# A change to a kernel

A Trainium2 kernel in Tile for eight cores. Each change is traced through the code before it is run; then its result is given, and at the end why.

## The inputs

From the reference program:

~~~python
kernel_name = 'mk_conv_seq_d2_conv_nchw192_914bc8'
~~~

The reference program's inputs, by name, type and shape, before any split over the cores:

~~~text
x: bfloat16 [8, 192, 64, 64]
L0_conv_ln_w: bfloat16 [192]
L0_conv_ln_b: bfloat16 [192]
L0_conv_in_proj_w: bfloat16 [384, 192]
L0_conv_conv_w: bfloat16 [192, 1, 3, 3]
L0_conv_conv_b: bfloat16 [192]
L0_conv_x_proj_w: bfloat16 [4, 20, 192]
L0_conv_dt_proj_w: bfloat16 [4, 192, 12]
L0_conv_dt_proj_b: bfloat16 [4, 192]
L0_conv_A_log: bfloat16 [4, 192, 4]
L0_conv_Ds: bfloat16 [4, 192]
L0_conv_out_norm_w: bfloat16 [192]
L0_conv_out_norm_b: bfloat16 [192]
L0_conv_out_proj_w: bfloat16 [192, 192]
L1_conv_g_w: bfloat16 [96, 192]
L1_conv_g_b: bfloat16 [96]
L1_conv_theta_w: bfloat16 [96, 192]
L1_conv_theta_b: bfloat16 [96]
L1_conv_phi_w: bfloat16 [96, 192]
L1_conv_phi_b: bfloat16 [96]
L1_conv_W_w: bfloat16 [192, 96]
L1_conv_W_b: bfloat16 [192]
~~~

## The kernel

This version passes the check below. Parts that the changes do not touch are left out, as marked.

~~~python
from contextlib import ExitStack
import ml_dtypes
import numpy as np
from concourse import mybir
from concourse.kernels.custom_comms.mesh import tile_mesh_allgather_device
BF = mybir.dt.bfloat16
F32 = mybir.dt.float32
I32 = mybir.dt.int32
AF = mybir.ActivationFunctionType
OP = mybir.AluOpType
AX = mybir.AxisListType
ET = mybir.EngineType
SLOTS = [0, 2, 1, 3]
S_MAX, S_MIN = 1e36, 1e-25
def input_shard_spec():
    return {"x": (("core_a", "core_b", "hbm"), None, None, None)}
def _consts():
    c = {}
    c["ident"] = np.eye(128)
    c["ones"] = np.ones((128, 256)) / 192.0
    rep = np.zeros((128, 4, 128))
    for s in range(4):
# ... lines 23 to 59 left out
def kernel(tc, ins, outs):
# ... lines 61 to 63 left out
    W = {
# ... lines 65 to 70 left out
    P = top.enter_context(tc.sbuf_pool(name="pers", bufs=1))
    PS = top.enter_context(tc.psum_pool(name="psb", bufs=2))
    PB = top.enter_context(tc.psum_pool(name="pbp", bufs=1))
    PSY = top.enter_context(tc.psum_pool(name="psy", bufs=2))
    turn = {"n": 0, "of": 3}
    def big():
        turn["n"] += 1
        return (PB if turn["n"] % turn["of"] == 2 else PS).tile([128, 1024], F32, name="big", tag="big")
    cs_ = _consts()
    call = np.concatenate([cs_[k] for k in cs_], axis=1).astype(bf)
    ctile = P.tile([128, call.shape[1]], BF, name="consts")
    C = {}
# ... lines 83 to 92 left out
    uA = P.tile([128, 4096], BF, name="uA")
    uB = P.tile([128, 2048], BF, name="uB")
    xdbl = P.tile([128, 4096], BF, name="xdbl")
    zdram = nc.dram_tensor("zscratch", [6, 128, 1024], BF)
    wx = P.tile([128, 2, 128], BF, name="wx")
    wth = P.tile([128, 2, 96], BF, name="wth")
    wph = P.tile([128, 2, 96], BF, name="wph")
    wg = P.tile([128, 2, 96], BF, name="wg")
    wwT = P.tile([128, 192], BF, name="wwT")
    wdt = P.tile([128, 6, 4, 32], BF, name="wdt")
    V1 = P.tile([128, 56], F32, name="V1")
    Aneg = P.tile([128, 24], F32, name="Aneg")
    VA = P.tile([128, 2, 8], F32, name="VA")
    VAb = P.tile([128, 2, 8], BF, name="VAb")
    V3 = P.tile([96, 2], F32, name="V3")
    V3b = P.tile([96, 2], BF, name="V3b")
    eps = P.tile([128, 1], F32, name="eps")
    rbias = P.tile([128, 2], F32, name="rbias")
    ibias = P.tile([128, 2], F32, name="ibias")
    zbias = P.tile([128, 6], F32, name="zbias")
    dsum = P.tile([128, 2], F32, name="dsum")
    wow = P.tile([128, 6, 192], BF, name="wow")
    wob = P.tile([128, 6, 192], BF, name="wob")
    dselA = P.tile([128, 128], BF, name="dselA")
    dselB = P.tile([128, 2, 64], BF, name="dselB")
    def full_mm(os_, w, cs, rAs, rB, hs=(0, 1)):
        for o, rA in zip(os_, rAs):
            mm(o, w[:, 0, cs], rA, start=True, stop=False)
        for o, h in zip(os_, hs):
            hr = slice(64 * h, 64 * h + 64)
            mm(o, w[hr, 1, cs], rB[hr, :], start=False, stop=True)
    def halves(p):
        return [p[:, 0:512], p[:, 512:1024]]
    ysball = P.tile([128, 6144], BF, name="ysball")
    ysb = [ysball[:, 1024 * j : 1024 * j + 1024] for j in range(6)]
    xhA = [ysball[:, 2048 + 1024 * i : 3072 + 1024 * i].rearrange("p (h l) -> p h l", h=2) for i in range(4)]
    xhB_ = P.tile([128, 2048], BF, name="xhB")
    xhB = [xhB_[:, 512 * i : 512 * i + 512] for i in range(4)]
    win = P.tile([128, 2, 384], BF, name="win")
    xdram = nc.dram_tensor("xscratch", [2, 4, 4, 4096], BF)
    QB = top.enter_context(tc.sbuf_pool(name="bc", bufs=1))
    Bs = [QB.tile([128, 4096], BF, name=f"B{s}") for s in range(4)]
    Cs = [QB.tile([128, 4096], BF, name=f"C{s}") for s in range(4)]
    QD = top.enter_context(tc.sbuf_pool(name="dt", bufs=2))
# ... lines 137 to 139 left out
    def rowv(t):
        return t.rearrange("p (a h w) -> p h w a", a=2, w=32)
    def colv(t):
        return t.rearrange("p (a h b w) -> p b w a h", a=2, b=2, w=32)
    def order(t, s, c):
        par, q = (c // 4) ^ (s % 2), c % 4
        if s < 2:
            return t[:, 2048 * par + 512 * q : 2048 * par + 512 * q + 512]
        return colv(t)[:, par, 8 * q : 8 * q + 8]
    def xd(s, c):
        return order(xdbl[:], s, c)
    def bc_pe(s, w, c2, copy):
        p = big()
        for e in range(2):
            mm(p[:, 512 * e : 512 * e + 512], selbc[:, 2 * s + w, :], xd(s, 2 * c2 + e), start=True, stop=True)
        copy((Bs, Cs)[w][s][:, 1024 * c2 : 1024 * c2 + 1024], p[:])
    def to_dram(ss):
        for s in ss:
            k = SLOTS[s]
            src = (xdbl if s < 2 else xdV)[32 * k + 12 : 32 * k + 20, :]
            for f in range(2):
                a = f ^ (s % 2)
                nc.sync.dma_start(
                    out=xdram[:, s, :, 2048 * f : 2048 * f + 2048], in_=src[:, 2048 * a : 2048 * a + 2048]
                )
    def bc(s, w, g=None):
        for n in range(4):
            o, i = (Bs, Cs)[w][s][32 * n : 32 * n + 32, :], xdram[w, s, n : n + 1, :].to_broadcast([32, 4096])
            if g is not None:
                o, i = (t.rearrange("p (f l) -> p f l", f=2)[:, :, 1024 * g : 1024 * g + 1024] for t in (o, i))
            nc.sync.dma_start(out=o, in_=i)
    with tc.sbuf_pool(name="pre1", bufs=1) as Q1, tc.sbuf_pool(name="pre", bufs=2) as Q:
# ... lines 172 to 189 left out
        S2 = Q1.tile([8, 256], BF, name="S2")
# ... lines 191 to 203 left out
        cw_r = Q1.tile([128, 2, 9], BF, name="cw_r")
# ... lines 205 to 207 left out
        nc.sync.dma_start(out=cw_r[64:128, 1, :], in_=cw[128:192, :])
        nc.scalar.preload_act_table_set("natural_log_exp_and_others")
        nc.sync.dma_start(out=ctile[:, 384:], in_=cst[:, :])
        t_x = Q1.tile([128, 256], BF, name="t_x")
        t_dt = Q1.tile([128, 2, 4, 32], BF, name="t_dt")
        S1 = Q1.tile([56, 128], BF, name="S1")
        AL = Q1.tile([56, 128], BF, name="AL")
        cwf = Q1.tile([128, 2, 9], F32, name="cwf")
        padA = Q1.tile([128, 66, 66], BF, name="padA")
        padB = Q1.tile([128, 34, 66], BF, name="padB")
# ... lines 218 to 249 left out
        def tr(o, i):
            n = i.shape[0]
            nc.tensor.transpose(o, i, ident[0:n, 0:n])
        def small():
            return PSY.tile([128, 512], F32, name="sm", tag="y")
        def put(t, rows, dst, col, dup=nc.vector.tensor_copy, evac=nc.vector.tensor_copy):
            dup(t[0:rows, 192:256], t[0:rows, 128:192])
            pb = small()[:].bitcast(BF)
            tr(pb[:, 0:rows], t[0:rows, 0:128])
            tr(pb[:, 128 : 128 + rows], t[0:rows, 128:256])
            evac(
                dst[:, :, col : col + rows], pb[:, 0:256].rearrange("p (s m) -> p s m", s=2)[:, :, 0:rows]
            )
# ... lines 263 to 265 left out
        def M(i):
            p = big()
            full_mm(halves(p), ones, allm, [xAh[:, h, 512 * i : 512 * i + 512] for h in range(2)], xB[:, 512 * i : 512 * i + 512])
            mub[i] = Q.tile([128, 2, 512], BF, name="mub")
            nc.scalar.copy(mub[i][:].rearrange("p h c -> p (h c)"), p[:])
        def S(i):
            cA[i] = Q.tile([128, 2, 512], BF, name="cA", bufs=3)
            cB[i] = Q.tile([128, 512], BF, name="cB", bufs=3)
            sA[i] = Q.tile([128, 2, 512], BF, name="sA")
            sB[i] = Q.tile([128, 512], BF, name="sB")
            for h in range(2):
                hr = slice(64 * h, 64 * h + 64)
                nc.vector.tensor_tensor(cB[i][hr, :], xB[hr, 512 * i : 512 * i + 512], mub[i][hr, h, :], OP.subtract)
            nc.gpsimd.tensor_tensor(sB[i][:], cB[i][:], cB[i][:], OP.mult)
            nc.vector.tensor_tensor(cA[i][:], xAh[:, :, 512 * i : 512 * i + 512], mub[i][:], OP.subtract)
            nc.vector.tensor_tensor(sA[i][:], cA[i][:], cA[i][:], OP.mult)
        def V(i):
            p = big()
            full_mm(halves(p), ones, allm, [sA[i][:, 0, :], sA[i][:, 1, :]], sB[i])
            lv = Q.tile([128, 1024], F32, name="lv")
            rsd[i] = Q.tile([128, 2, 512], BF, name="rs")
            nc.scalar.activation(lv[:], p[:], AF.Ln, bias=eps[:])
            nc.scalar.activation(rsd[i][:].rearrange("p h c -> p (h c)"), lv[:], AF.Exp, scale=-0.5)
        def H(i):
            nc.vector.tensor_tensor(xhA[i], cA[i][:], rsd[i][:], OP.mult)
            for h in range(2):
                hr = slice(64 * h, 64 * h + 64)
                nc.vector.tensor_tensor(xhB[i][hr, :], cB[i][hr, :], rsd[i][hr, h, :], OP.mult)
        def I(i):
            pa = big()
# ... lines 296 to 311 left out
        def halo():
            pb = small()
            full_mm([pb[0:64, 0:64]], win, slice(128, 192), [xhA[0][:, 1, 0:64]], xhB[0][:, 0:64], (1,))
            full_mm([pb[64:128, 0:64]], win, slice(128, 192), [xhA[3][:, 0, 448:512]], xhB[3][:, 448:512], (0,))
            nc.vector.tensor_scalar(padB[0:64, 33, 1:65], pb[0:64, 0:64], ibias[0:64, 1:2], None, OP.add)
            nc.vector.tensor_scalar(padB[64:128, 0, 1:65], pb[64:128, 0:64], ibias[64:128, 1:2], None, OP.add)
        def vecs(r):
            nc.vector.tensor_copy(S2[0:r, 192:256], S2[0:r, 128:192])
            pb = small()[:].bitcast(BF)
            tr(pb[:, 0:r], S2[0:r, 0:128])
            tr(pb[:, 8 : 8 + r], S2[0:r, 128:256])
            nc.vector.tensor_copy(VAb[:, :, 0:r], pb[:, 0:16].rearrange("p (a b) -> p a b", a=2)[:, :, 0:r])
            nc.vector.tensor_copy(VA[:, :, 0:r], VAb[:, :, 0:r])
        def w_in(m, eng=nc.vector):
            if m < 2:
                put(t_in[m], 128, winr, 128 * m)
            else:
                put(t_in[m], 128, winr, 128 * m, nc.gpsimd.tensor_copy, nc.scalar.copy)
            ms = slice(128 * m, 128 * m + 128)
            for s in range(2):
                eng.tensor_scalar(win[:, s, ms], winr[:, s, ms], VA[:, s, 0:1], None, OP.mult)
        def b_in():
            p = small()
# ... lines 335 to 345 left out
        def w_zrep():
            t = wzrep
            for s in range(2):
                nc.gpsimd.tensor_copy(
                    t[:, s], winr[:, s, 192:384].rearrange("p (j d) -> p j d", j=6).unsqueeze(2).to_broadcast([128, 6, 4, 32])
                )
        def b_z():
            t = wzrep
            p = small()
            for j in range(6):
                mm(p[:, j : j + 1], t[:, 0, j].rearrange("p q d -> p (q d)"), VAb[:, 0, 1:2], start=j == 0, stop=False, skip_group_check=True)
            for j in range(6):
                mm(p[:, j : j + 1], t[0:64, 1, j].rearrange("p q d -> p (q d)"), VAb[0:64, 1, 1:2], start=False, stop=j == 5, skip_group_check=True)
            nc.scalar.copy(zbias[:], p[:, 0:6])
        def taps(a):
            for t9 in range(9):
                nc.gpsimd.tensor_scalar(diag[:, a, t9, :], ident[:], cwf[:, a, t9 : t9 + 1], None, OP.mult)
        def w_x():
            put(t_x, 128, wx, 0, nc.gpsimd.tensor_copy, nc.scalar.copy)
        def w_dt():
            pb = small()[:].bitcast(BF)
            tr(pb[:, 0:128], t_dt[:, 0, :, :].rearrange("p k r -> p (k r)"))
            tr(pb[:, 128:192], t_dt[0:64, 1, :, :].rearrange("p k r -> p (k r)"))
            for s, k in enumerate(SLOTS):
                rs = slice(32 * k, 32 * k + 32)
                nc.scalar.copy(wdt[rs, :, s, :], pb[rs, 0:192].rearrange("p (j d) -> p j d", j=6))
        def w_a():
            nc.gpsimd.tensor_copy(
                S1[32:56, :].rearrange("p (n d) -> p n d", n=4), AL[32:56, :].rearrange("p (d n) -> p n d", n=4)
            )
            pb = small()[:].bitcast(BF)
            tr(pb[:, 0:56], S1[:])
            nc.scalar.copy(V1[:], pb[:, 0:56])
            nc.scalar.activation(Aneg[:], V1[:, 32:56], AF.Exp)
            nc.vector.tensor_scalar(Aneg[:], Aneg[:], -1.0, -1.0e36, OP.mult, OP.max)
        def w_vec():
            pb = small()[:].bitcast(BF)
            tr(pb[0:96, 0:2], S3)
            nc.scalar.copy(V3b[:], pb[0:96, 0:2])
            nc.gpsimd.tensor_copy(V3[:], V3b[:])
            pb = small()[:].bitcast(BF)
            tr(pb[0:96, 0:128], t_w[:, 0, :])
            tr(pb[0:96, 128:192], t_w[0:64, 1, :])
            nc.scalar.copy(wwT[0:96, :], pb[0:96, 0:192])
        def w_q(m):
            put(t_q[m], 96, (wth, wph, wg)[m], 0, nc.gpsimd.tensor_copy, nc.scalar.copy)
        def w_rb():
            for a in range(2):
                p = small()
                if a == 0:
                    mm(p[:, 0:1], wwT[0:96, 0:128], V3b[:, 1:2], start=True, stop=True)
                else:
                    for h in range(2):
                        mm(p[64 * h : 64 * h + 64, 0:1], wwT[0:96, 128:192], V3b[:, 1:2], start=True, stop=True)
                nc.scalar.activation(rbias[:, a : a + 1], p[:, 0:1], AF.Identity, bias=VA[:, a, 3:4])
        def w_d():
            nc.vector.reduce_sum(dsum[:], VA[:, :, 4:8], axis=AX.X)
            nc.gpsimd.tensor_scalar(dselA[:], ident[:], dsum[:, 0:1], None, OP.mult)
            nc.gpsimd.tensor_scalar(dselB[:].rearrange("p h c -> p (h c)"), ident[:], dsum[:, 1:2], None, OP.mult)
        def w_copies():
            for a, rows in ((0, 128), (1, 64)):
                nc.gpsimd.tensor_copy(
                    wo_t[a][0:rows],
                    t_or[0:rows, a, :].rearrange("c (j d) -> c j d", j=6).unsqueeze(2).to_broadcast([rows, 6, 4, 32]),
                )
        def w_out(a):
# ... lines 412 to 417 left out
            for dst, v0 in ((wow, 0), (wob, 6)):
                nc.gpsimd.tensor_tensor(
                    dst[:, :, 128 * a : 128 * a + rows],
                    wo_s,
                    V1[:, v0 : v0 + 6].unsqueeze(2).to_broadcast([128, 6, rows]),
                    OP.mult,
                )
        def unrow(dst, r0, nr, v, a):
            nc.scalar.activation(
                dst[:].rearrange("p (a h w) -> p a h w", a=2, w=32)[:, :, r0 : r0 + nr, :],
                v.rearrange("p r (w a) -> p a r w", a=2),
                AF.Silu,
                bias=VA[:, a, 2:3],
            )
        def conv(a, c2, es=(0, 1)):
# ... lines 433 to 449 left out
        def conv_ew(eng, a, r0, nr):
            pad = (padA, padB)[a]
            acc = Q1.tile([128, nr, 64], F32, name=f"acc{a}{r0}")
            for t9 in range(9):
                dy, dx = divmod(t9, 3)
                w, v = cwf[:, a, t9 : t9 + 1], pad[:, r0 + dy : r0 + dy + nr, dx : dx + 64]
                if t9 == 0:
                    eng.tensor_scalar(acc[:], v, w, None, OP.mult)
                else:
                    eng.scalar_tensor_tensor(acc[:], v, w, acc[:], OP.mult, OP.add)
            return acc
        def silu_ew(a, r0, nr, acc):
            unrow((uA, uB)[a], r0, nr, acc[:], a)
# ... lines 463 to 475 left out
        def col_order(c2):
            for b in range(2):
                nc.vector.tensor_copy(
                    xdV[:].rearrange("p (b w a h) -> p b w a h", b=2, a=2, h=32)[:, b, :, :, 8 * c2 : 8 * c2 + 8],
                    colv(xdbl[:])[:, b, :, :, 8 * c2 : 8 * c2 + 8],
                )
# ... lines 482 to 493 left out
        M(2)
        b_in()
        H(0)
        V(1)
        S(2)
        I(0)
        M(3)
        nc.gpsimd.tensor_copy(cwf[:], cw_r[:])
        H(1)
        V(2)
        S(3)
        taps(0)
        I(1)
        H(2)
        V(3)
        I(2)
        H(3)
        vecs(8)
        w_a()
        I(3)
        halo()
        taps(1)
        w_copies()
        w_d()
        aA = conv_ew(nc.vector, 0, 40, 8)
        aB = conv_ew(nc.vector, 1, 16, 16)
        aA2 = conv_ew(nc.vector, 0, 56, 8)
        fill += [w_x, w_dt]
        conv(0, 0)
        fill += [lambda: w_in(2, nc.gpsimd), w_vec, lambda: (w_zrep(), w_q(0)), lambda: w_q(1), lambda: w_q(2)]
        fill += [lambda: w_out(0), lambda: w_out(1), w_rb, b_z]
        conv(1, 0)
        conv(0, 1)
        silu_ew(0, 40, 8, aA)
        xproj(0)
        conv(0, 2, (0,))
        silu_ew(1, 16, 16, aB)
        xproj(1)
        for w in range(2):
            for c2 in (0, 2):
                bc_pe(0, w, c2, nc.vector.tensor_copy)
        col_order(0)
        col_order(1)
        conv(0, 3, (0,))
        silu_ew(0, 56, 8, aA2)
        xproj(2)
        xproj(3)
        to_dram((0, 1))
        bc(0, 0, 1)
        bc(1, 0)
        bc(0, 1, 1)
        col_order(2)
        col_order(3)
    with tc.sbuf_pool(name="scan", bufs=2) as Q:
        dts, dtus = {}, {}
        units = []
        for j in range(6):
            for s in range(4):
                for n, g in enumerate((1, 0) if s % 2 else (0, 1)):
                    units.append((j, s, g, n))
        NU = len(units)
        NPE = 4
        def zgate(j):
            p = big()
            cs = slice(192 + 32 * j, 224 + 32 * j)
            for half in range(2):
                for c in range(2):
                    for q in range(4):
                        i, h = 2 * (q % 2) + c, q // 2
                        o = p[32 * q : 32 * q + 32, 512 * c : 512 * c + 512]
                        hr = slice(64 * h, 64 * h + 64)
                        if half == 0:
                            mm(o, win[:, 0, cs], xhA[i][:, h, :], start=True, stop=False)
                        else:
                            mm(o, win[hr, 1, cs], xhB[i][hr, :], start=False, stop=True)
            z = Q.tile([128, 2048], BF, name="cbd", bufs=1)
            t, zb = z[:, 0:1024], z[:, 1024:2048]
            nc.scalar.activation(zb, p[:], AF.Identity, bias=zbias[:, j : j + 1])
            nc.scalar.activation(t, zb, AF.Tanh, scale=0.5)
            nc.vector.scalar_tensor_tensor(t, t, 1.0, zb, OP.add, OP.mult)
            nc.sync.dma_start(out=zdram[j], in_=t)
        def soft(j, c2):
            if c2 == 0:
                dts[j] = QD.tile([128, 4096], BF, name="dt")
            p = big()
            for e in range(2):
                for s in range(4):
                    o = p[32 * s : 32 * s + 32, 512 * e : 512 * e + 512]
                    mm(o, wdt[:, j, s, :], xd(s, 2 * c2 + e), start=True, stop=True)
            nc.scalar.activation(
                dts[j][:, 1024 * c2 : 1024 * c2 + 1024], p[:], AF.Softplus, bias=V1[:, 12 + j : 13 + j]
            )
        def u_order(j, c2):
            p = big()
            for e in range(2):
                c = 2 * c2 + e
                q = c % 4
                for s in range(4):
                    o = p[32 * s : 32 * s + 32, 512 * e : 512 * e + 512]
                    par = (c // 4) ^ (s % 2)
                    if j < 4:
                        mm(o, ua[:, j, 0:32], order(uA[:], s, c), start=True, stop=True)
                    elif s < 2:
                        c0 = 1024 * par + 512 * (q % 2)
                        mm(o, ub[:, q // 2, j - 4, 0:32], uB[:, c0 : c0 + 512], start=True, stop=True)
                    else:
                        pv = o.rearrange("p (w a h) -> p w a h", a=2, h=32)
                        for hh in range(2):
                            mm(
                                pv[:, :, :, 16 * hh : 16 * hh + 16],
                                ub[:, hh, j - 4, 0:32],
                                colv(uB[:])[:, par, 8 * q : 8 * q + 8],
                                start=hh == 0,
                                stop=hh == 1,
                                skip_group_check=True,
                            )
            return p
        def u4(j, c2):
            if c2 == 0:
                dtus[j] = QD.tile([128, 4096], BF, name="dtu")
            nc.scalar.copy(dtus[j][:, 1024 * c2 : 1024 * c2 + 1024], u_order(j, c2)[:])
        def dtu0(c2):
            if c2 == 0:
                dtus[0] = QD.tile([128, 4096], BF, name="dtu")
            cs = slice(1024 * c2, 1024 * c2 + 1024)
            nc.vector.tensor_tensor(dtus[0][:, cs], u_order(0, c2)[:], dts[0][:, cs], OP.mult)
        def dtu(j, c2):
            cs = slice(1024 * c2, 1024 * c2 + 1024)
            nc.vector.tensor_tensor(dtus[j][:, cs], dtus[j][:, cs], dts[j][:, cs], OP.mult)
        bt, dr, at, bp, ht, cbd, yps = {}, {}, {}, {}, {}, {}, {}
        def load(u):
            j, s, g, n = units[u]
            bt[u] = Q.tile([128, 2, 1024], BF, name="b", bufs=5)
            todo = [(bt[u], dtus[j])]
            if u >= NPE:
                dr[u] = Q.tile([128, 2, 1024], BF, name="d", bufs=4)
                todo = [(dr[u], dts[j])] + todo
            for t, src in todo:
                src = src[32 * s : 32 * s + 32, :].rearrange("p (f l) -> p f l", f=2)[:, :, 1024 * g : 1024 * g + 1024]
                for m in range(4):
                    q = nc.gpsimd if u < 2 and m > 1 else nc.sync
                    q.dma_start(out=t[32 * m : 32 * m + 32, :, :], in_=src)
        def decay1(u):
            j, s, g, n = units[u]
            col = 6 * SLOTS[s] + j
            if u < NPE:
                dr[u] = Q.tile([128, 2, 1024], BF, name="d", bufs=4)
                for f in (1, 0):
                    p = big()
                    for e in range(2):
                        l0 = 2048 * f + 1024 * g + 512 * e
                        mm(p[:, 512 * e : 512 * e + 512], rep[:, s, :], dts[j][:, l0 : l0 + 512], start=True, stop=True)
                    nc.scalar.activation(dr[u][:, f, :], p[:], AF.Exp, scale=Aneg[:, col : col + 1])
                return
            nc.scalar.activation(dr[u][:], dr[u][:], AF.Exp, scale=Aneg[:, col : col + 1])
        def decay(u):
            j, s, g, n = units[u]
            col = 6 * SLOTS[s] + j
            at[u] = Q.tile([128, 1024], F32, name="a", bufs=3)
            p = big()
            for f in range(2):
                for e in range(2):
                    l0 = 2048 * f + 1024 * g + 512 * e
                    mm(p[:, 512 * e : 512 * e + 512], rep[:, s, :], dts[j][:, l0 : l0 + 512], start=f == 0, stop=f == 1)
            nc.scalar.activation(at[u][:], p[:], AF.Exp, scale=Aneg[:, col : col + 1])
        def half(t, g):
            return t[:].rearrange("p (f l) -> p f l", f=2)[:, :, 1024 * g : 1024 * g + 1024]
        def bmul(u, eng=nc.gpsimd):
            j, s, g, n = units[u]
            eng.tensor_tensor(bt[u][:], bt[u][:], half(Bs[s], g), OP.mult)
        def carry(u):
            nc.vector.tensor_tensor(dr[u][:, 1, :], dr[u][:, 1, :], bt[u][:, 0, :], OP.mult)
        def pairsum(u):
            bp[u] = PB.tile([128, 1024], F32, name="bp", tag="big")
            for r, st_, sp in ((bt[u][:, 1, :], True, False), (dr[u][:, 1, :], False, True)):
                for e in range(2):
                    es = slice(512 * e, 512 * e + 512)
                    mm(bp[u][:, es], ident, r[:, es], start=st_, stop=sp)
        def scan(u):
            j, s, g, n = units[u]
            rev = s % 2 == 1
            ht[u] = Q.tile([128, 1026], BF, name="h", bufs=2)
            st = slice(None, None, -1) if rev else slice(None)
            o, edge = (ht[u][:, 0:1024], ht[u][:, 1024:1025]) if rev else (ht[u][:, 2:1026], ht[u][:, 1:2])
            if n == 0:
                init = 0.0
                nc.vector.memset(edge, 0.0)
            else:
                init = ht[u - 1][:, 0:1] if rev else ht[u - 1][:, 1025:1026]
                nc.vector.tensor_copy(edge, init)
            nc.vector.tensor_tensor_scan(o[:, st], at[u][:, st], bp[u][:, st], init, OP.mult, OP.add)
        def cfold(u, eng):
            j, s, g, n = units[u]
            eng.tensor_tensor(dr[u][:, 0, :], dr[u][:, 0, :], half(Cs[s], g)[:, 0, :], OP.mult)
        def cmul(u):
            j, s, g, n = units[u]
            h0, hp = (0, 1) if s % 2 == 1 else (2, 1)
            nc.vector.tensor_tensor(bt[u][:, 1, :], ht[u][:, h0 : h0 + 1024], half(Cs[s], g)[:, 1, :], OP.mult)
            nc.vector.tensor_tensor(bt[u][:, 0, :], ht[u][:, hp : hp + 1024], dr[u][:, 0, :], OP.mult)
        CB = Q.tile([128, 2048], BF, name="CB", bufs=1)
        cst_ = {}
        def cb_load():
            for w in range(2):
                cst_[w] = (Q.tile([128, 2048], BF, name="cbd", bufs=1) if w else CB)[0:16, :]
                nc.sync.dma_start(out=cst_[w], in_=xdram[w, :, :, 0:2048].rearrange("s n l -> (s n) l"))
        def cb_make():
            nc.vector.tensor_tensor(cst_[1], cst_[0], cst_[1], OP.mult)
            for c2 in range(2):
                p = big()
                for e in range(2):
                    l0 = 1024 * c2 + 512 * e
                    mm(p[:, 512 * e : 512 * e + 512], C["selcb"][0:16, :], cst_[1][:, l0 : l0 + 512], start=True, stop=True)
                nc.scalar.copy(CB[:, 1024 * c2 : 1024 * c2 + 1024], p[:])
        def cb_mul(j):
            cbd[j] = Q.tile([128, 2048], BF, name="cbd", bufs=1)
            nc.vector.tensor_tensor(cbd[j][:], CB[:], dtus[j][:, 0:2048], OP.mult)
        def cb_sum(j, s):
            w = ident[:, 32 * s : 32 * s + 32]
# ... lines 712 to 714 left out
                    o = yps[j][c][32 * q : 32 * q + 32, :]
                    r0 = 16 * q + 8 * c
                    if s < 2:
                        o, r = o.rearrange("p (l a) -> p a l", a=2)[:, s % 2, :], t[:, 32 * r0 : 32 * r0 + 256]
                    else:
                        o = o.rearrange("p (h a w) -> p a h w", a=2, w=64)[:, s % 2]
                        r = t.rearrange("p (w h) -> p h w", h=32)[:, r0 // 2 : r0 // 2 + 4, :]
                    mm(o, w, r, start=False, stop=False, skip_group_check=True)
        def ysum(u):
            j, s, g, n = units[u]
            hc = bt[u]
            if s == 0 and n == 0:
                yps[j] = [PSY.tile([128, 512], F32, name=f"yp{c}", tag="y") for c in range(2)]
                for c in range(2):
                    for q in range(4):
                        r0 = 16 * q + 8 * c
                        if j < 4:
                            w, r = dselA[:, 32 * j : 32 * j + 32], rowv(uA[:])[:, r0 : r0 + 8]
                        else:
                            w = dselB[:, q // 2, 32 * (j - 4) : 32 * (j - 4) + 32]
                            r = rowv(uB[:])[:, r0 % 32 : r0 % 32 + 8]
                        mm(yps[j][c][32 * q : 32 * q + 32, :], w, r, start=True, stop=False, skip_group_check=True)
            yp = yps[j]
            last = s == 3 and n == 1
            hx = hc[:, ::-1, :] if s % 2 else hc[:]
            if s < 2:
                hv = hx.rearrange("p a (h w) -> p h w a", w=32)
                for c in range(2):
                    for qq in range(2):
                        q = 2 * g + qq
                        mm(
                            yp[c][32 * q : 32 * q + 32, :],
                            C["ssum"],
                            hv[:, 16 * qq + 8 * c : 16 * qq + 8 * c + 8],
                            start=False,
                            stop=False,
                            skip_group_check=True,
                        )
            else:
                hv = hx.rearrange("p a (w h) -> p h a w", h=32)
                for c in range(2):
                    for q in range(4):
                        o = yp[c][32 * q : 32 * q + 32, :].rearrange("p (h a w) -> p h a w", a=2, w=64)
                        mm(
                            o[:, :, :, 32 * g : 32 * g + 32],
                            C["ssum"],
                            hv[:, 8 * q + 4 * c : 8 * q + 4 * c + 4],
                            start=False,
                            stop=last,
                            skip_group_check=True,
                        )
            for s2 in ({5: (0, 1), 6: (2, 3)}.get(2 * s + n, ()) if j == 0 else {0: (0, 1), 1: (2, 3)}.get(2 * s + n, ())):
                cb_sum(j, s2)
            if last:
                for c in range(2):
                    o = ysb[j][:, 512 * c : 512 * c + 512]
                    if j == 5 and c == 1:
                        nc.vector.tensor_copy(o, yp[c][:])
                    else:
                        nc.scalar.copy(o, yp[c][:])
        extra, tail = ({u: [] for u in range(-4, NU + 2)} for _ in range(2))
        for j in range(6):
            tail[10 + j] += [lambda j=j: zgate(j)]
        for j in range(1, 6):
            b0 = 8 * (j - 1)
            for i, c2 in enumerate((0, 2, 1, 3)):
                tail[max(b0 - 2 + i, (1, 1, 2, 2)[i])] += [lambda j=j, c2=c2: u4(j, c2)]
                (tail[b0 + 1] if i < 2 else extra[b0 + 2]).append(lambda j=j, c2=c2: soft(j, c2))
                extra[b0 + 3 + i] += [lambda j=j, c2=c2: dtu(j, c2)]
            extra[8 * j] += [lambda j=j: cb_mul(j)]
        tail[4] += [cb_make, lambda: cb_mul(0)]
        for k, f in enumerate((lambda: bc(2, 0), lambda: bc(2, 1), lambda: bc(3, 0), lambda: (bc(3, 1), cb_load()))):
            tail[k] += [f]
        x1A, x1B = Cs[2], uB
        x1Ah = x1A[:].rearrange("p (h l) -> p h l", h=2)
        th = Bs[3][0:97, :].rearrange("p (i h c) -> p i h c", i=4, h=2)
        ph = uA[0:97, :].rearrange("p (i h c) -> p i h c", i=4, h=2)
        gT = xdbl[:, 0 : 32 * 97].rearrange("p (m o) -> p m o", o=97)
        def A1(h, i):
            return x1A[:, 2048 * h + 512 * i : 2048 * h + 512 * i + 512]
        def B1(i):
            return x1B[:, 512 * i : 512 * i + 512]
        yc = [Cs[0][:, 1024 * j : 1024 * j + 1024] for j in range(4)] + [Bs[1][:, 1024 * j : 1024 * j + 1024] for j in range(2)]
        sq = [Bs[1][:, 2048 + 1024 * j : 3072 + 1024 * j] for j in range(2)] + [
            Cs[1][:, 1024 * j : 1024 * j + 1024] for j in range(4)
        ]
        lv = Bs[2][:, 0:2048].bitcast(F32)
        rs_ = Bs[2][:, 2048:3072]
        mub = Bs[2][:, 3072:4096]
        st = {}
        mus, vars_, pas, pbs = {}, {}, {}, {}
        def reload():
            st["xA"], st["xB"] = dts[4], Bs[0][:, 2048:4096]
            st["zs"] = [dtus[4][:, 1024 * j : 1024 * j + 1024] for j in range(4)]
            st["zs"] += [Bs[0][:, 1024 * j : 1024 * j + 1024] for j in range(2)]
            nc.sync.dma_start(out=st["xA"][:], in_=xv[0:128, :])
            for j in range(4):
                nc.sync.dma_start(out=st["zs"][j], in_=zdram[j])
        def reload2():
            for j in (4, 5):
                nc.sync.dma_start(out=st["zs"][j], in_=zdram[j])
            for h in range(2):
                nc.sync.dma_start(out=st["xB"][64 * h : 64 * h + 64, :], in_=xv[128:192, 2048 * h : 2048 * h + 2048])
        def shift(i, part):
            zs = st["zs"]
            c = i % 2
            cs = slice(512 * c, 512 * c + 512)
            hq = [(h, slice(32 * (2 * h + i // 2), 32 * (2 * h + i // 2) + 32)) for h in range(2)]
            xa = st["xA"][:].rearrange("p (h l) -> p h l", h=2)[:, :, 512 * i : 512 * i + 512]
            xb = st["xB"][:, 512 * i : 512 * i + 512]
            p = big()
            for h, qs in hq if part == 0 else ():
                mm(p[:, 512 * h : 512 * h + 512], ident, xa[:, h, :], start=True, stop=False)
            for j in range(6) if part == 0 else ():
                for h, qs in hq:
                    mm(p[:, 512 * h : 512 * h + 512], wob[qs, j, 0:128], zs[j][qs, cs], start=False, stop=j == 5)
            if part == 0:
                nc.scalar.copy(xa, p[:].rearrange("p (h l) -> p h l", h=2))
                return
            for h, qs in hq:
                hs = slice(64 * h, 64 * h + 64)
                mm(p[hs, 512 * h : 512 * h + 512], ident[:, hs], xb, start=True, stop=False)
            for j in range(6):
                for h, qs in hq:
                    hs = slice(64 * h, 64 * h + 64)
                    mm(p[hs, 512 * h : 512 * h + 512], wob[qs, j, 128:192], zs[j][qs, cs], start=False, stop=j == 5)
            for h, qs in hq:
                hs = slice(64 * h, 64 * h + 64)
                nc.scalar.copy(xb[hs, :], p[hs, 512 * h : 512 * h + 512])
        def mean(js):
            if js[0] == 0:
                p = big()
                for c in range(2):
                    mus[c] = p[:, 512 * c : 512 * c + 512]
            for c in range(2):
                for j in js:
                    mm(mus[c], C["blk"], ysb[j][:, 512 * c : 512 * c + 512], start=j == 0, stop=j == 5)
            if js[-1] == 5:
                for c in range(2):
                    nc.scalar.copy(mub[:, 512 * c : 512 * c + 512], mus[c])
        def cut(c):
            return slice(512 * c, 512 * c + 512)
        def center(c, act):
            cs = cut(c)
            for j in range(6):
                nc.vector.tensor_tensor(yc[j][:, cs], ysb[j][:, cs], mub[:, cs], OP.subtract)
                if j in act:
                    nc.scalar.activation(sq[j][:, cs], yc[j][:, cs], AF.Square)
                else:
                    nc.vector.tensor_tensor(sq[j][:, cs], yc[j][:, cs], yc[j][:, cs], OP.mult)
        def gate(c, gp):
            for j in range(6):
                eng = nc.gpsimd if j in gp else nc.vector
                eng.tensor_tensor(ysb[j][:, cut(c)], yc[j][:, cut(c)], st["zs"][j][:, cut(c)], OP.mult)
        def var(c):
            cs = cut(c)
            v = PSY.tile([128, 512], F32, name="var", tag="y")
            for j in range(6):
                mm(v[:], C["blk"], sq[j][:, cs], start=j == 0, stop=j == 5)
            nc.scalar.activation(lv[:, cs], v[:], AF.Ln, bias=eps[:])
            nc.scalar.activation(rs_[:, cs], lv[:, cs], AF.Exp, scale=-0.5)
        def scale(c):
            for j in JO:
                nc.vector.tensor_tensor(ysb[j][:, cut(c)], ysb[j][:, cut(c)], rs_[:, cut(c)], OP.mult)
        def tiles(c):
            for i in (c, c + 2):
                for h in range(2):
                    q = 2 * h + i // 2
                    yield i, h, slice(32 * q, 32 * q + 32)
        def startA(c):
            for i in (c, c + 2):
                pas[i] = big()
                for h in range(2):
                    xa = st["xA"][:, 2048 * h + 512 * i : 2048 * h + 512 * i + 512]
                    mm(pas[i][:, 512 * h : 512 * h + 512], ident, xa, start=True, stop=False)
        def startB(c):
            p = big()
            for n, i in enumerate((c, c + 2)):
                pbs[i] = p[:, 512 * n : 512 * n + 512]
                for h in range(2):
                    hs = slice(64 * h, 64 * h + 64)
                    xb = st["xB"][:, 512 * i : 512 * i + 512]
                    mm(pbs[i][hs, :], ident[:, hs], xb, start=True, stop=False, skip_group_check=True)
        def projA(c, w, src, stop):
            for j in JO:
                for i, h, qs in tiles(c):
                    o = pas[i][:, 512 * h : 512 * h + 512]
                    mm(o, w[qs, j, 0:128], src[j][qs, cut(c)], start=False, stop=stop and j == 2)
        def projB(c, w, src, stop):
            for j in JO:
                for i, h, qs in tiles(c):
                    o = pbs[i][64 * h : 64 * h + 64, :]
                    mm(o, w[qs, j, 128:192], src[j][qs, cut(c)], start=False, stop=stop and j == 2, skip_group_check=True)
        JO = (3, 4, 5, 0, 1, 2)
        def residA(c):
            for n, i in enumerate((c, c + 2)):
                o, p = x1Ah[:, :, 512 * i : 512 * i + 512], pas[i][:].rearrange("p (h l) -> p h l", h=2)
                if n == 0:
                    nc.scalar.copy(o, p)
                else:
                    nc.vector.tensor_copy(o, p)
        def residB(c):
            nc.vector.tensor_copy(B1(c), pbs[c])
            nc.scalar.copy(B1(c + 2), pbs[c + 2])
        def heads(i):
            p, p2 = big(), big()
            a = [A1(0, i), A1(1, i)]
            for w, pp in ((wth, p), (wph, p2)):
                for h in range(2):
                    mm(pp[0:96, 512 * h : 512 * h + 512], w[:, 0, :], a[h], start=True, stop=False)
            for w, pp in ((wth, p), (wph, p2)):
                for h in range(2):
                    hr = slice(64 * h, 64 * h + 64)
                    mm(pp[0:96, 512 * h : 512 * h + 512], w[hr, 1, :], B1(i)[hr, :], start=False, stop=True)
            nc.vector.tensor_scalar(th[0:96, i, :, :].rearrange("p h c -> p (h c)"), p[0:96, :], V3[:, 0:1], None, OP.add)
            nc.scalar.copy(ph[0:96, i, :, :].rearrange("p h c -> p (h c)"), p2[0:96, :])
            g = [PSY.tile([128, 512], F32, name="g", tag="y") for h in range(2)]
            for part in range(2):
                for m in range(4):
                    ms = slice(128 * m, 128 * m + 128)
                    for h in range(2):
                        hr = slice(64 * h, 64 * h + 64)
                        o = g[h][:, 96 * m : 96 * m + 96]
                        if part == 0:
                            mm(o, a[h][:, ms], wg[:, 0, :], start=m == 0, stop=False, skip_group_check=True)
                        else:
                            mm(o, B1(i)[hr, ms], wg[hr, 1, :], start=False, stop=m == 3, skip_group_check=True)
            for h in range(2):
                t0 = 8 * i + 4 * h
                o, p = gT[:, t0 : t0 + 4, 0:96], g[h][:, 0:384].rearrange("p (m o) -> p m o", m=4)
                if h:
                    nc.scalar.copy(o, p)
                else:
                    nc.vector.tensor_copy(o, p)
        extra[38] += [reload]
        extra[40] += [reload2, lambda: nc.gpsimd.memset(gT[:, :, 96:97], 1.0)]
        tail[45] += [lambda: nc.scalar.preload_act_table_set("natural_log_exp_and_others")]
        for k, a in enumerate(((1, 0), (1, 1), (3, 0), (3, 1))):
            tail[42 + k] += [lambda a=a: shift(*a)]
        dv, ac = nc.vector.tensor_copy, nc.scalar.copy
        nc.scalar.preload_act_table_set("softplus_and_others")
        to_dram((2, 3))
        soft(0, 0)
        soft(0, 2)
        dtu0(0)
        dtu0(2)
        load(0)
        soft(0, 1)
        soft(0, 3)
        nc.scalar.preload_act_table_set("exp_and_others")
        decay1(0)
        dtu0(1)
        dtu0(3)
        load(1)
        bc(1, 1)
        load(2)
        bmul(0, nc.vector)
        turn["of"] = 99999
        turn["n"] = 3
        carry(0)
        decay(0)
        pairsum(0)
        cfold(0, nc.vector)
        decay1(1)
        decay(1)
        bmul(1, nc.vector)
        while fill:
            fill.pop(0)()
        for u in range(NU):
            if u >= 1:
                ysum(u - 1)
            for f in extra[u]:
                f()
            if u + 3 < NU:
                load(u + 3)
            if u + 2 < NU:
                decay(u + 2)
                decay1(u + 2)
                bmul(u + 2)
            if u + 1 < NU:
                gp = u % 5 in (1, 3) and u > 4
                if gp:
                    cfold(u + 1, nc.gpsimd)
                carry(u + 1)
            scan(u)
            if u + 1 < NU:
                pairsum(u + 1)
            for f in tail[u]:
                f()
            cmul(u)
            if u + 1 < NU and not gp:
                cfold(u + 1, nc.vector)
            if u == 46:
                mean(range(5))
        ysum(NU - 1)
        turn["of"] = 3
        turn["n"] = 0
        mean([5])
        startA(0)
        projA(0, wob, st["zs"], False)
        center(0, range(6))
        var(0)
        center(1, (3, 4, 5))
        gate(0, (0, 1, 2))
        startB(0)
        projB(0, wob, st["zs"], False)
        scale(0)
        gate(1, (0, 1, 2))
        projA(0, wow, ysb, True)
        residA(0)
        var(1)
        scale(1)
        projB(0, wow, ysb, True)
        residB(0)
        startA(1)
        startB(1)
        projA(1, wow, ysb, True)
        residA(1)
        projB(1, wow, ysb, True)
        residB(1)
        for i in (0, 2, 1, 3):
            heads(i)
    top_manual.close()
    with tc.sbuf_pool(name="att2", bufs=2) as Q, tc.sbuf_pool(name="att3", bufs=1) as Q1:
        thf, phf = Bs[3][0:97, :], uA[0:97, :]
        sums = Q1.tile([128, 32], F32, name="sums")
        smm = Q1.tile([128, 2], F32, name="smm")
        everys = {}
        def key(n):
            return 8 * (0, 2, 1, 3)[n // 8] + n % 8
        CH = [(256 * c, (0, 1)) for c in range(6)] + [(256 * c, (h,)) for c in (6, 7) for h in range(2)]
        def scores(c, b, kk):
            c0, hs = CH[c]
            w = 256 * len(hs)
            nk = 1024 // w
            p = big()
            for e in range(nk):
                m = key(b * nk + e)
                mm(
                    p[:, w * e : w * e + w],
                    phf[0:kk, 128 * m : 128 * m + 128],
# ... lines 1056 to 1059 left out
            e_ = Q.tile([128, 1024], BF, name="e", bufs=4)
            nc.scalar.activation(e_[:], p[:], AF.Exp)
            return e_
        def values(yq, c, b, e_):
            ns = 2 * len(CH[c][1])
            nk, w = 8 // ns, 128 * ns
            for e in range(nk):
                n = b * nk + e
                for s in range(ns):
                    mm(
                        yq[:, 128 * s : 128 * s + 97],
                        e_[:, w * e + 128 * s : w * e + 128 * s + 128],
                        gT[:, key(n), :],
                        start=n == 0 and s == 0,
                        stop=n == 31,
                        skip_group_check=True,
                    )
        def norm(c, yq):
# ... lines 1078 to 1082 left out
            rc = Q.tile([128, 4], F32, name="rc")
            nc.vector.reciprocal(rc[:, 0:ns], sm)
            yn = Q.tile([128, 4, 96], BF, name="yn")
            nc.vector.tensor_tensor(
                yn[:, 0:ns, :], yv[:, :, 0:96], rc[:, 0:ns].unsqueeze(2).to_broadcast([128, ns, 96]), OP.mult
            )
            return yn
        def flip(c, yq, yn):
            ns = 2 * len(CH[c][1])
            yb = yq[:].bitcast(BF)
            for s in range(ns):
                nc.tensor.transpose(yb[0:96, 128 * s : 128 * s + 128], yn[:, s, :], ident[:])
            yt = Q.tile([96, 512], BF, name="yt")
            nc.vector.tensor_copy(yt[:, 0 : 128 * ns], yb[0:96, 0 : 128 * ns])
            return yt
        def outA(c, o, yt, mine):
            c0, hs = CH[c]
            w = 256 * len(hs)
            mm(o[:, 0:w], wwT[0:96, 0:128], yt[:, 0:w], start=True, stop=True)
            nc.vector.scalar_tensor_tensor(
                mine[:, 0:w].rearrange("p (h l) -> p h l", l=256),
                o[:, 0:w].rearrange("p (h l) -> p h l", l=256),
                rbias[:, 0:1],
                x1Ah[:, hs[0] : hs[-1] + 1, c0 : c0 + 256],
                OP.add,
                OP.add,
            )
        def outB(c, o, yt, mine):
            c0, hs = CH[c]
            w = 256 * len(hs)
            for n, h in enumerate(hs):
                mm(o[64 * h : 64 * h + 64, 0:256], wwT[0:96, 128:192], yt[:, 256 * n : 256 * n + 256], start=True, stop=True)
            rs = slice(64 * hs[0], 64 * hs[-1] + 64)
            nc.vector.scalar_tensor_tensor(
                mine[rs, w : w + 256], o[rs, 0:256], rbias[rs, 1:2], x1B[rs, c0 : c0 + 256], OP.add, OP.add
            )
            if len(hs) == 1:
                nc.gpsimd.memset(mine[64 - 64 * hs[0] : 128 - 64 * hs[0], w : w + 256], 0.0)
        def send(c, mine, flagged):
            c0, hs = CH[c]
            w = 256 * len(hs) + 256
            if flagged:
                nc.vector.tensor_reduce(smm[:, 0:1], sums[:], AX.X, OP.max)
                nc.vector.tensor_reduce(smm[:, 1:2], sums[:], AX.X, OP.min)
                nc.vector.tensor_scalar(mine[:, w : w + 1], smm[:, 0:1], S_MAX, None, OP.is_gt)
# ... lines 1128 to 1130 left out
            every = Q.tile([128, 8, w + 2], BF, name=f"every{w}")
# ... lines 1132 to 1143 left out
        def attend(kk, check):
            LAG = 2
            steps = [(c, b) for c, (c0, hs) in enumerate(CH) for b in range(8 * len(hs))]
            es, yqs, st = {}, {}, {}
            todo = {}
            with tc.manual_schedule(engines={ET.PE, ET.Activation}):
                for t in range(len(steps) + LAG + 16):
                    if t < len(steps):
                        es[t] = scores(*steps[t], kk)
                    for f in todo.pop(t, ()):
                        f()
                    v = t - LAG
                    if 0 <= v < len(steps):
                        c, b = steps[v]
                        if b == 0:
                            yqs[c] = PSY.tile([128, 512], F32, name="yq", tag="y")
                        values(yqs[c], c, b, es.pop(v))
                        if b == 8 * len(CH[c][1]) - 1:
                            late = c >= len(CH) - 2
                            def s1(c=c):
                                st[c] = {"yn": norm(c, yqs[c]), "mine": Q.tile([128, 770], BF, name="mine")}
                            def s2(c=c):
                                st[c]["yt"] = flip(c, yqs[c], st[c]["yn"])
                            def s3(c=c, late=late):
                                st[c]["o"] = big() if late else None
                                outA(c, st[c]["o"][:, 0:512] if late else yqs[c][:], st[c]["yt"], st[c]["mine"])
                            def s4(c=c, late=late):
                                outB(c, st[c]["o"][:, 512:1024] if late else yqs[c][:], st[c]["yt"], st[c]["mine"])
                                send(c, st[c]["mine"], check and c == len(CH) - 1)
                            for d, f in ((1, s1), (2, s2), (3, s3), (4, s4)):
                                todo.setdefault(t + d, []).append(f)
        attend(96, True)
        fl = Q1.tile([128, 2], BF, name="fl")
        fint = Q1.tile([1, 1], I32, name="fint")
        nc.vector.tensor_reduce(fl[:, 0:1], everys[len(CH) - 1][:, :, 512:514], AX.XY, OP.max)
        nc.vector.memset(fl[:, 1:2], 1.0)
        p = big()
# ... lines 1181 to 1183 left out
        with tc.If(bad > 0):
            nc.gpsimd.memset(ph[96:97, :, :, :], 1.0)
            mx = Q1.tile([128, 32, 4], F32, name="mx")
# ... lines 1187 to 1198 left out
            nm = Q1.tile([128, 32], BF, name="nm")
            mxr = Q1.tile([128, 32], F32, name="mxr")
            nc.vector.reduce_max(mxr[:], mx[:], axis=AX.X)
            nc.vector.tensor_scalar(nm[:], mxr[:], -1.0, None, OP.mult)
            p = big()
            pbt = p[:].bitcast(BF)
            nc.tensor.transpose(pbt[0:32, 0:128], nm[:], ident[:])
            nmT = Q1.tile([32, 128], BF, name="nmT")
# ... lines 1207 to 1211 left out
~~~

## The check

Each version is built for the chip and then run in the instruction-level simulator with its race detector on. The run must end, and the outputs must be finite and agree with the reference within bounds. A version can fail by a data race, a semaphore race, a deadlock, NaN or inf, wrong values, a read of memory that it has not written, or a refusal by the build. The simulator fills memory that was never written with NaN and refuses most reads of bytes that still belong to an earlier tile. Tile gives a tile its slot at its first write; tiles of one tag take their slots in the order in which the code first writes them, while other ready work may be reordered; a deadlock over slots is found when the kernel is built. The race detector takes semaphore waits and drains, with what follows from them, as order. Queue order serves between TensorE's matmuls and transposes, except in the row-tile case below; on another engine it does not order a compute instruction's write after an earlier compute instruction's read, whatever the distance. It also counts as data races, when nothing orders them, two engines on one PSUM bank and 32-partition quadrant, reads included; two matmuls from different row tiles of one tiling mode into one bank and quadrant; and two Pool instructions in which different Q7 cores both read or both write the same 16 partitions, the cores being counted from each operand's start partition. A wait on an engine's compute instruction covers its earlier compute instructions. Most reads of SBUF or PSUM bytes last written under another tensor's name are refused, padding included.

## Change 1, to the kernel above

~~~diff
--- before.py
+++ after.py
@@ -553,6 +553,7 @@
                     units.append((j, s, g, n))
         NU = len(units)
         NPE = 4
+        zt = {}
         def zgate(j):
             p = big()
             cs = slice(192 + 32 * j, 224 + 32 * j)
@@ -570,6 +571,9 @@
             t, zb = z[:, 0:1024], z[:, 1024:2048]
             nc.scalar.activation(zb, p[:], AF.Identity, bias=zbias[:, j : j + 1])
             nc.scalar.activation(t, zb, AF.Tanh, scale=0.5)
+            zt[j] = t, zb
+        def zmul(j):
+            t, zb = zt[j]
             nc.vector.scalar_tensor_tensor(t, t, 1.0, zb, OP.add, OP.mult)
             nc.sync.dma_start(out=zdram[j], in_=t)
         def soft(j, c2):
@@ -612,32 +616,33 @@
             if c2 == 0:
                 dtus[j] = QD.tile([128, 4096], BF, name="dtu")
             nc.scalar.copy(dtus[j][:, 1024 * c2 : 1024 * c2 + 1024], u_order(j, c2)[:])
-        def dtu0(c2):
+        def dtu0(c2, j=0):
             if c2 == 0:
-                dtus[0] = QD.tile([128, 4096], BF, name="dtu")
+                dtus[j] = QD.tile([128, 4096], BF, name="dtu")
             cs = slice(1024 * c2, 1024 * c2 + 1024)
-            nc.vector.tensor_tensor(dtus[0][:, cs], u_order(0, c2)[:], dts[0][:, cs], OP.mult)
+            nc.vector.tensor_tensor(dtus[j][:, cs], u_order(j, c2)[:], dts[j][:, cs], OP.mult)
         def dtu(j, c2):
             cs = slice(1024 * c2, 1024 * c2 + 1024)
             nc.vector.tensor_tensor(dtus[j][:, cs], dtus[j][:, cs], dts[j][:, cs], OP.mult)
         bt, dr, at, bp, ht, cbd, yps = {}, {}, {}, {}, {}, {}, {}
+        def spread(u, t, src):
+            j, s, g, n = units[u]
+            src = src[32 * s : 32 * s + 32, :].rearrange("p (f l) -> p f l", f=2)[:, :, 1024 * g : 1024 * g + 1024]
+            for m in range(4):
+                q = nc.gpsimd if u < 2 and m > 1 else nc.sync
+                q.dma_start(out=t[32 * m : 32 * m + 32, :, :], in_=src)
         def load(u):
-            j, s, g, n = units[u]
-            bt[u] = Q.tile([128, 2, 1024], BF, name="b", bufs=5)
-            todo = [(bt[u], dtus[j])]
-            if u >= NPE:
-                dr[u] = Q.tile([128, 2, 1024], BF, name="d", bufs=4)
-                todo = [(dr[u], dts[j])] + todo
-            for t, src in todo:
-                src = src[32 * s : 32 * s + 32, :].rearrange("p (f l) -> p f l", f=2)[:, :, 1024 * g : 1024 * g + 1024]
-                for m in range(4):
-                    q = nc.gpsimd if u < 2 and m > 1 else nc.sync
-                    q.dma_start(out=t[32 * m : 32 * m + 32, :, :], in_=src)
+            bt[u] = Q.tile([128, 2, 1024], BF, name="b", bufs=4)
+            spread(u, bt[u], dtus[units[u][0]])
+        def loadd(u):
+            if NPE <= u < NU:
+                dr[u] = Q.tile([128, 2, 1024], BF, name="d", bufs=5)
+                spread(u, dr[u], dts[units[u][0]])
         def decay1(u):
             j, s, g, n = units[u]
             col = 6 * SLOTS[s] + j
             if u < NPE:
-                dr[u] = Q.tile([128, 2, 1024], BF, name="d", bufs=4)
+                dr[u] = Q.tile([128, 2, 1024], BF, name="d", bufs=5)
                 for f in (1, 0):
                     p = big()
                     for e in range(2):
@@ -774,11 +779,16 @@
                         nc.scalar.copy(o, yp[c][:])
         extra, tail = ({u: [] for u in range(-4, NU + 2)} for _ in range(2))
         for j in range(6):
-            tail[10 + j] += [lambda j=j: zgate(j)]
+            tail[(10, 12, 14, 18, 20, 22)[j]] += [lambda j=j: zgate(j)]
+            extra[(11, 13, 15, 19, 21, 23)[j]] += [lambda j=j: zmul(j)]
         for j in range(1, 6):
             b0 = 8 * (j - 1)
             for i, c2 in enumerate((0, 2, 1, 3)):
-                tail[max(b0 - 2 + i, (1, 1, 2, 2)[i])] += [lambda j=j, c2=c2: u4(j, c2)]
+                if j == 1:
+                    (tail[2] if i < 2 else extra[3]).append(lambda c2=c2: soft(1, c2))
+                    extra[4 + i] += [lambda c2=c2: dtu0(c2, 1)]
+                    continue
+                tail[b0 - 2 + i] += [lambda j=j, c2=c2: u4(j, c2)]
                 (tail[b0 + 1] if i < 2 else extra[b0 + 2]).append(lambda j=j, c2=c2: soft(j, c2))
                 extra[b0 + 3 + i] += [lambda j=j, c2=c2: dtu(j, c2)]
             extra[8 * j] += [lambda j=j: cb_mul(j)]
@@ -952,7 +962,7 @@
         for k, a in enumerate(((1, 0), (1, 1), (3, 0), (3, 1))):
             tail[42 + k] += [lambda a=a: shift(*a)]
         dv, ac = nc.vector.tensor_copy, nc.scalar.copy
-        nc.scalar.preload_act_table_set("softplus_and_others")
+        nc.scalar.preload_act_table_set("softplus")
         to_dram((2, 3))
         soft(0, 0)
         soft(0, 2)
@@ -978,6 +988,8 @@
         decay1(1)
         decay(1)
         bmul(1, nc.vector)
+        bmul(2)
+        decay1(2)
         while fill:
             fill.pop(0)()
         for u in range(NU):
@@ -985,12 +997,14 @@
                 ysum(u - 1)
             for f in extra[u]:
                 f()
+            loadd(u + 4)
             if u + 3 < NU:
                 load(u + 3)
+                decay1(u + 3)
             if u + 2 < NU:
                 decay(u + 2)
-                decay1(u + 2)
-                bmul(u + 2)
+                if u:
+                    bmul(u + 2)
             if u + 1 < NU:
                 gp = u % 5 in (1, 3) and u > 4
                 if gp:
~~~

### Trace

1. The diff, hunk by hunk.
- `zgate(j)` is split: PE and Activation work stays, while the multiply and the store to `zdram[j]` move into `zmul(j)`, through dict `zt`. Tag `cbd`, bufs=1.
- `dtu0` gains a `j`: PSUM `u_order(j, c2)` times `dts[j]` into `dtus[j]` (tag `dtu`, bufs=2).
- `load` is split into `load` (tag `b`, 5 to 4 bufs) and `loadd` (tag `d`, 4 to 5 bufs), both using `spread`.
- zgate moves to tails 10,12,14,18,20,22 and zmul to extras 11,13,15,19,21,23. For j=1, `soft` goes to tail[2] and extra[3], `dtu0(c2, 1)` to extra[4+i], and `u4`/`dtu` are dropped.
- The table set name becomes `"softplus"`.
- `bmul(2)` and `decay1(2)` run before the loop. In the loop come `loadd(u + 4)`, `load(u + 3)`, `decay1(u + 3)`, and `bmul(u + 2)` only if u is not 0.

2. Does tag `cbd` (one slot) stay in turn? At u=10, `ysum(9)` performs the last `cb_sum` for j=1 (key 1), then tail[10] writes z for j=0, and extra[11] multiplies and stores it. z(1) is written at tail[12] and finished at 13, z(2) at 14 and 15. `cb_mul(2)` in extra[16] follows. Its last `cb_sum` is in `ysum(17)` at u=18, ahead of tail[18]. z(5) is written at tail[22] and finished at extra[23], and `cb_mul(3)` comes at 24. Every tile has its last use before the next one's first write. Earlier, `cb_load` at tail[3], `cb_make` and `cb_mul(0)` at tail[4], and the last key-6 use at u=7 precede `cb_mul(1)` at 8.

3. Does zgate still read live inputs? `xhA[0]` occupies the bytes of `ysb[2]`, which is written when j=2 ends, in `ysum(23)` at u=24. The last zgate is at tail[22], two trips earlier. `reload` reads `zdram` from u=38, after the last store at 23.

4. Slots of `b`, four. Before the loop `load(0)`, `load(1)`, `load(2)` fill three; at u=0 `load(3)` takes the fourth. At u=1, `ysum(0)` reads `bt[0]` before `load(4)` needs its slot. In general `load(u+3)` needs `bt[u-1]`, and `ysum(u - 1)` opens that trip. At u=44 the last one, `load(47)`, needs `bt[43]`, read by `ysum(43)`. No cycle.

5. Slots of `d`, five. First writes run 0, 1, 2, then at u=0 `loadd(4)` and after it `decay1(3)`: five tiles with no reuse. At u=1 `loadd(5)` needs one back; `dr[0]` was last read in `cmul(0)` at u=0. In a middle trip, u=20, `loadd(24)` needs `dr[19]`, read by `cmul(19)` at trip 19. `decay1(7)` at u=4 works on `dr[7]`, loaded at u=3. At the end `NPE <= u < NU` stops `loadd` after u=43. It closes.

6. Is `dts[1]` ready for `loadd`? `loadd(8)` at u=4 reads columns 0:1024 and 2048:3072 (c2 0 and 2), written at tail[2]. `loadd(9)` at u=5 reads c2 1 and 3, written at extra[3]. `decay(8)` at u=6 is later still. The order holds.

7. Is `dtus[1]` ready for `load`? `enumerate((0, 2, 1, 3))` with `extra[4 + i]` gives c2=0 at u=4, c2=2 at u=5, c2=1 at u=6, c2=3 at u=7. `load(8)` runs at u=5, after `extra[5]`. Unit 8 is (1, 0, 0, 0), so g=0 needs columns 0:1024 and 2048:3072, that is c2 0 and 2. Both are written.

8. Unit 9 is (1, 0, 1, 1): s=0 is even, so n=1 has g=1. `spread` selects `[:, :, 1024 * g : 1024 * g + 1024]`, columns 1024:2048 and 3072:4096. `load(9)` is called at u=6, where `load(u + 3)` comes after the extras of trip 6. c2=1 has been written in that trip. Columns 3072:4096 belong to c2=3, whose writer stands in extra[7], one trip later.

9. Does anything else write `dtus[1][:, 3072:4096]` first? `u4(1, …)`, formerly at tail[1] and tail[2], is removed by `continue`, and `dtu(1, …)` with it. Formerly those multiplies ran at `b0 + 3 + i`, 3 to 6, just in time for `load(9)`. For j=2 the pattern is kept: extras 11 to 14, and `load(17)` at u=14. For j=1 it is one trip late.

10. Could reordering bring the writer forward? In program order the four DMAs of `load(9)` read bytes that the later `tensor_tensor` writes, so Tile tracks that as a write after a read and keeps the write behind the DMAs. No schedule lets c2=3 arrive first, and no race arises.

11. What lies there? `QD` has two `dtu` slots, and `dtus[0]` still occupies the first: its tile was first written before the loop. `dtus[1]` is the second tile of the tag, so its slot has had no earlier holder. The bytes are unwritten NaN fill, and the DMA that is to fill `bt[9][:, 1, :]` reads them. A later effect would be NaN through `bmul(9)` and `pairsum(9)`.

12. Remaining places. `dtus[2]` is first written at tail[6] into the slot of `dtus[0]`, last read by `load(7)` and `cb_mul(0)` at u=4. `dtu0` gives VectorE one PSUM input and one SBUF input, as the PSUM rule of the Trainium skill (at most one PSUM tensor input) allows. `uA` is intact until the attention stage. The Trainium skill does not say whether a set named `"softplus"` exists, so that stays an unproved refusal by the build. `cb_sum`'s inner lines are left out but not decisive.

13. Weighing: slots, `cbd` and `dts` are in order. The certain fault is `load(9)` at u=6 reading columns 3072:4096 of `dtus[1]`, first written at extra[7]. It is met on every schedule, as a read of unwritten memory, ahead of any NaN in an output. The forecast is a failure by an unwritten read.

Verdict before the run: it reads memory that it has not written, or goes out of bounds (chance of passing: 4 in 100).

### Result

The version read memory that it had not written, or went out of bounds.

~~~text
concourse.bass_interp.WorkerFailure: Worker process crashed during simulation: 1 (exit code 1), 2 (exit code 1), 3 (exit code 1), 4 (exit code 1), 5 (exit code 1), 6 (exit code 1), 7 (exit code 1), 8 (exit code 1)
Worker 1 raised RuntimeError: Attempt to read data for sbuf tensor dtu_1107 (id: 112) accessed memory that's partially uninitialized
(The other workers' errors are in this exception's `raised`, and on stderr.)
~~~

## Trying a fix

Steps 8 to 11 found it: `dtu_1107`, partially uninitialized on all eight workers, fits `dtus[1]`, whose columns 3072:4096 `load(9)` reads before `extra[7]` writes them. The line `extra[4 + i]` must become `extra[3 + i]`, the spacing that `j` from 2 up keeps.

~~~diff
--- before.py
+++ after.py
@@ -787,5 +787,5 @@
                 if j == 1:
                     (tail[2] if i < 2 else extra[3]).append(lambda c2=c2: soft(1, c2))
-                    extra[4 + i] += [lambda c2=c2: dtu0(c2, 1)]
+                    extra[3 + i] += [lambda c2=c2: dtu0(c2, 1)]
                     continue
                 tail[b0 - 2 + i] += [lambda j=j, c2=c2: u4(j, c2)]
~~~

The four writes now stand in extras 3 to 6, so `load(8)` at u=5 and `load(9)` at u=6 find their columns written. `dtu0(0, 1)` in `extra[3]` needs only `dts[1]` columns 0:1024, written at `tail[2]`. No tile is added, and the second `dtu` slot is not needed earlier by another product. Left-out lines and a fault that the crash hid remain risks; the slots of `b`, `d` and `cbd` recount cleanly. Chance of passing: 88 in 100.

The patched version passed the check.

The run confirms that moving the four products cures the fault; the patched version was not run on a chip. All four products of `j=1` come a trip earlier than the change placed them, and the rest of the change stays. The try says "partially uninitialized on all eight workers": eight workers crashed, but only worker 1's error text is printed. No hunk is proven alone.

## Why change 1 failed

The rule, from the code, is that a tile's columns must be written before the DMA that copies them is issued. Before the change, `dtu(j, c2)` at `b0 + 3 + i` finished the last block in the extras of u=6, ahead of `load(u + 3)`. A chip would be harmed as well (not run): the copy takes stale bytes into `bt[9]`, and the later write cannot reach that copy.

The trace in hindsight. Steps 7 to 9 decided it, and they hold. The patched version keeps `preload_act_table_set("softplus")`, which settles step 12's open doubt for the build.

To carry over. When the writes of a tile are moved to later trips of a software pipeline, set the trip of each column block's write against the trip in which the first prefetch reads that block, counting the prefetch distance.
